# A change to a kernel

A Trainium2 kernel in raw Bass. Each change is traced through the code before it is run; then its result is given, and at the end why.

## The inputs

From the reference program:

~~~python
kernel_name = 'mk_early_fusion_d1_tok_img512_r4_da2f59'
~~~

The reference program's inputs, by name, type and shape:

~~~text
x: float32 [128, 3, 196, 196]
txt: float32 [128, 128, 128]
L0_tok_W: float32 [128, 588]
L0_tok_b: float32 [128]
L0_tok_token: float32 [1, 128]
L0_tok_pos: float32 [197, 128]
L0_attn_Wk: float32 [128, 32]
L0_attn_bk: float32 [32]
L0_attn_Wq: float32 [128, 32]
L0_attn_bq: float32 [32]
L0_attn_Wv: float32 [128, 128]
L0_attn_bv: float32 [128]
L0_attn_set_weights: float32 [4]
L0_attn_pos_freqs: float32 [8]
L0_attn_Wg: float32 [128, 128]
L0_attn_bg: float32 [128]
L0_attn_pos_weight: float32 [1]
L0_attn_Wo: float32 [128, 128]
L0_attn_bo: float32 [128]
L0_ffn_gate_w: float32 [64, 128]
L0_ffn_w1: float32 [64, 128, 64]
L0_ffn_w3: float32 [64, 128, 64]
L0_ffn_w2: float32 [64, 64, 128]
L0_ffn_sw1: float32 [128, 128]
L0_ffn_sw3: float32 [128, 128]
L0_ffn_sw2: float32 [128, 128]
~~~

## The kernel

This version passes the check below. Parts that the changes do not touch are left out, as marked.

~~~python
from contextlib import ExitStack
import numpy as np
import concourse.bass as bass
from concourse import mybir
F32 = mybir.dt.float32
BF16 = mybir.dt.bfloat16
I32 = mybir.dt.int32
U32 = mybir.dt.uint32
ALU = mybir.AluOpType
ACT = mybir.ActivationFunctionType
AX = mybir.AxisListType
B, C, H, G = 128, 3, 196, 14
P = H // G
D = 128
NIMG = G * G + 1
NTXT = 128
L = NIMG + NTXT
# ... lines 18 to 20 left out
PAIRS = B // 2
TILE = 128
TILES = [(0, TILE), (TILE, NIMG - TILE), (NIMG, NTXT)]
NT = len(TILES)
T1 = TILES[1][1]
BELOW = [L - i * TILE for i in range(NT)]
BEGIN = [sum(BELOW[0:i]) for i in range(NT + 1)]
CP = C * P
XW = G * H
PATCHES = G * G
CHUNKS = [(0, 5), (5, 5), (10, 4)]
COPIES = 3
SHIFT = 5
KROWS = COPIES * CP
# ... lines 35 to 38 left out
SPARE = 4 * TILE
# ... lines 40 to 51 left out
for _n, _w in (("ident", 128), ("pos", L), ("tok", 2 * NT), ("sel", SETS), ("query", 1), ("key", 1), ("delta", 2), ("dpos", 1),
# ... lines 53 to 57 left out
def constants():
# ... lines 59 to 63 left out
    put("ident", np.eye(128))
# ... lines 65 to 68 left out
    q1 = np.arange(TILE, L)[None, :]
    m1 = p + TILE <= q1
    q2 = np.arange(2 * TILE, L)[None, :]
    m2 = (p + NIMG <= q2) & (p + NIMG >= 2 * TILE)
    mask = np.concatenate([m0, m1, m2], 1).astype(np.float32)
    n = np.concatenate([invn[:, i * TILE:L] for i in range(NT)], 1)
# ... lines 75 to 83 left out
    put("dump", TOKENS + p + TILE * np.arange(4)[None, :])
    put("empty", TOKENS + (8 * p + np.arange(8)[None, :]) % SPARE)
    return t
BEHIND = 2
class Pair:
    def __init__(self, c):
        self.c = c
    def back(self, n):
        return Pair(self.c - n)
    @property
    def u(self):
        return self.c % 2
    @property
    def x(self):
        return self.c % 4
    def runs(self, more=0):
        return 0 <= self.c < PAIRS + more
    def count(self):
        return self.c + 1
    def uses(self, of):
        return self.c // of + 1
LATER = tuple(range(8, PAIRS, 11))[0:5]
def later(pair):
# ... lines 107 to 112 stand in the diff
def wait(eng, sem, pair, back):
    q = pair.back(back)
    if q.runs():
        eng.wait_ge(sem, q.count())
def wait_dma(eng, sems, pair, each, back=0):
    q = pair.back(back)
    if q.runs():
        n = len(sems)
        eng.wait_ge(sems[q.c % n], q.uses(n) * (16 * each))
class Experts:
    def __init__(self, j, m):
        self.j, self.m = j, m
    def number(self):
        return self.j * 4 + self.m
    def next(self):
        return Experts(self.j, self.m + 1)
    @property
    def u(self):
        return self.m % 2
    @property
# ... lines 133 to 139 left out
def wait_expert(eng, sem, pair, back=0, each=1):
    n = pair.number() + (1 - back)
    if not pair.fixed() or n > 0:
        eng.wait_ge(sem, n * each)
def is_first(pair):
    return pair.fixed() and pair.number() == 0
def is_last(pair):
    return pair.fixed() and pair.number() == E // 2 - 1
def program(nc, t, out, slots_d):
    ctx = ExitStack()
    with ctx:
# ... lines 151 to 160 left out
        ident = cst("ident")
        w_tok = sb("w_tok", [KROWS, SHIFT, D])
# ... lines 163 to 165 left out
        pos_t = sb("pos_t", [D, NIMG])
# ... lines 167 to 177 left out
        sw1 = sb("sw1", [D, D])
        sw3 = sb("sw3", [D, D])
# ... lines 180 to 192 left out
        img = sb("img", [128, 2 * XW + XW + 2 * 2 * SHIFT * PATCHES])
        raw = img[0:2 * CP, 0:2 * XW].rearrange("p (u w) -> p u w", u=2)
        cols = img[0:2 * CP, 2 * XW:3 * XW].rearrange("p (b t) -> p b t", b=P)
        xk = img[0:KROWS, 3 * XW:].rearrange("p (u s m t) -> p u s m t", u=2, s=2, m=SHIFT)
        h_t = sb("h_t", [D, 2, 2 * TILE])
# ... lines 198 to 221 left out
        x2_t = sb("x2_t", [D, 2, L])
# ... lines 223 to 227 left out
        both = sb("both", [128, 2 * NT + 1, E], BF16)
# ... lines 229 to 244 left out
        sl = sb("sl", [D, 2, L])
        su = sb("su", [D, 2, L])
# ... lines 247 to 252 left out
        x2_l = sb("x2_l", [D, len(LATER), 2, L])
        rows_l = sb("rows_l", [128, len(LATER) - 1, 2 * NT, D])
        def rows_of(i):
            if i < len(LATER) - 1:
# ... lines 257 to 259 left out
        def columns_of(pair):
            return x2_l[:, LATER.index(pair.c)] if later(pair) else x2_t
# ... lines 262 to 273 left out
        xe_t = part(2, 4 * TILE)
# ... lines 275 to 287 left out
        emate = sb("emate", [128, 4])
        ekept = sb("ekept", [128, 4])
        edump = sb("edump", [128, 4])
        emove = sb("emove", [128, 4])
        etokf = sb("etokf", [128, 2, 4])
        etok = sb("etok", [128, 4, 4], I32)
        ye = part(4, 4, D)
        ysum = part(4, 4, D)
        mate = sb("mate", [128, 4, 4, CAP])
        bank = ctx.enter_context(nc.psum_tensor("bank", [128, 8, 512], F32))
        s_const, s_wload, s_init, s_small = sem("s_const"), sem("s_wload"), sem("s_init"), sem("s_small")
        s_zero = sem("s_zero")
        l_rows, l_f1, l_f3, l_sl = sem("l_rows"), sem("l_f1"), sem("l_f3"), sem("l_sl")
        l_su, l_o, l_fin, l_store = sem("l_su"), sem("l_o"), sem("l_fin"), sem("l_store")
        s_late, s_wtok = sem("s_late"), sem("s_wtok")
        s_pre_v, s_pre_a, s_pre_p, s_pre_pe = sem("s_pre_v"), sem("s_pre_a"), sem("s_pre_p"), sem("s_pre_pe")
        s_setup, s_mask, s_wraw = sem("s_setup"), sem("s_mask"), sem("s_wraw")
        s_xin, s_txt, s_store = sems("s_xin"), sems("s_txt"), sems("s_store")
        s_scat = [sem(f"s_scat{x}") for x in range(4)]
        s_spread = [sems(f"s_spread{n}") for n in range(COPIES)]
# ... lines 308 to 314 stand in the diff
        enames = """e_tr e_xt e_z e_silu e_g e_y0 e_sel e_wd e_wm e_w e_cur e_ya e_yb e_comb e_sum
            e_rows e_prep e_psum e_same e_pm e_place e_mate e_mt e_kept e_move e_tok""".split()
        X = {n: sem(n) for n in enames}
        e_load = [sem(f"e_load{i}") for i in range(4)]
        e_add = sems("e_add")
        block = ctx.enter_context(nc.Block())
        N_W = 5
        N_SMALL = 4
        N_LATE = 4 + 2 + 6 + 3
        def first_columns(eng, n):
            b0, count = CHUNKS[n]
            return eng.tensor_copy(cols[:, b0:b0 + count, :], raw[:, 0, :].rearrange("p (t b) -> p b t", b=P)[:, b0:b0 + count, :])
        colr = lambda n: t[n].rearrange("(h o) -> h o", o=1)
        row = lambda n, w: t[n].rearrange("(o h) -> o h", o=1).to_broadcast([128, w])
        @block.sync
        def _(sp):
            def empty_slots(n):
                pieces = SLOTS // 1024
                if n == 0:
                    sp.wait_ge(s_pre_p, 3)
# ... lines 335 to 350 left out
            def text(q):
                wait(sp, S["v_hb"], q, 2)
                txt = t["txt"][2 * q.c:2 * q.c + 2]
                sp.dma_start(h[:, q.u, :, 2, :], txt.rearrange("s p d -> p s d")).then_inc(s_txt[q.u], 16)
            def spread(q, n):
                b0, nb = CHUNKS[n]
                for i in range(2):
                    sp.dma_start(xk[n * CP:(n + 1) * CP, q.u, i, 0:nb, :], cols[i * CP:(i + 1) * CP, b0:b0 + nb, :])\
# ... lines 359 to 368 left out
            def store(q):
                sp.wait_ge(S["v_fin"], q.count())
# ... lines 371 to 374 left out
            def load_later():
                sp.wait_ge(s_init, 16 * (SLOTS // 1024 + 1))
                for i, c in enumerate(LATER):
# ... lines 378 to 380 left out
                    for x, (t0, _) in enumerate(TILES):
                        sp.dma_start(f[:, x], o[t0:t0 + TILE]).then_inc(l_rows, 16)
            def body(k):
                n3 = k.back(-3)
                n2 = k.back(-2)
                n1 = k.back(-1)
                p3 = k.back(3)
                if n1.runs():
                    if not first(n1):
# ... lines 390 to 398 left out
                if n2.runs():
                    if not first(n2):
                        spread_2(n2)
                    if not first(n2):
                        spread_1(n2)
                    if not first(n2):
# ... lines 405 to 411 left out
            sp.dma_start(pos_raw[:, 0, :], t["L0_tok_pos"][0:TILE, :]).then_inc(s_wload, 16)
            sp.dma_start(pos_raw[0:T1, 1, :], t["L0_tok_pos"][TILE:NIMG, :]).then_inc(s_wload, 16)
# ... lines 414 to 453 left out
        def _(pool):
# ... lines 455 to 462 left out
            pool.wait_ge(s_const, 16)
            g.tensor_copy(init_rows[:, :, T_COL], cst("empty")).then_inc(s_pre_p, 1)
            pool.wait_ge(s_pre_p, 3)
            def rstd(q):
                pool.wait_ge(S["v_ve"], q.count())
                half = 0 if q.runs() else 2 * NT
                g.tensor_tensor(out=rs[:, q.u, half:], in0=ve[:, q.u, half:], in1=neg_half[:, half:], op=ALU.pow).then_inc(S["p_rs"], 1)
            def ready(q):
                if first(q):
                    pool.wait_ge(s_init, 16 * (SLOTS // 1024 + 1))
                pool.wait_ge(S["v_slot"], q.count())
            def scatter(q, part):
                i = part % NT
                nt = TILES[i][1]
                for r in range(TOPK):
                    g.indirect_dma_start(
                        out=slots_d, out_offset=bass.IndirectOffsetOnAxis(
                            ap=slot[0:nt, q.x, r, part:part + 1], axis=0),
                        in_=xs[0:nt, q.x, part, :], in_offset=None, bounds_check=SLOTS - 1,
# ... lines 482 to 487 stand in the diff
                    scatter(p8, 0)
                    scatter(p8, 1)
                    scatter(p8, 2)
                if p4.runs(BEHIND):
                    rstd(p4)
# ... lines 493 to 498 stand in the diff
                pool.wait_ge(s_store[u], 16 * NT * (PAIRS // 2))
            pool.wait_ge(l_store, 16 * NT * len(LATER))
            last_row = pool.to_reg(TOKENS + SPARE - 1)
            def add(q):
                for e, ready in enumerate(("e_ya", "e_yb")):
                    wait_expert(pool, X[ready], q)
                    wait_expert(pool, e_add[e], q, 1, 32)
                    for m in (2 * e, 2 * e + 1):
                        g.indirect_dma_start(
                            out=out, out_offset=bass.IndirectOffsetOnAxis(ap=etok[:, q.load, m:m + 1], axis=0),
                            in_=ysum[:, q.load, m, :], in_offset=None, bounds_check=last_row,
                            compute_op=ALU.add).then_inc(e_add[e], 16)
            expert_pairs(pool, add)
            for e in range(2):
                pool.wait_ge(e_add[e], (E // 2) * 32)
        @block.scalar
        def _(act):
            a = nc.scalar
            def turn_columns(q, n):
# ... lines 518 to 537 left out
            def late_loads():
# ... lines 539 to 543 left out
                for name, dst in (("L0_attn_Wv", wv), ("L0_attn_Wg", wg), ("L0_attn_Wo", wo), ("L0_ffn_sw1", sw1),
                                  ("L0_ffn_sw3", sw3), ("L0_ffn_sw2", sw2)):
# ... lines 546 to 554 left out
            for i in range(2):
                act.dma_start(xk[CP:2 * CP, 0, i, 0:count, :], cols[i * CP:(i + 1) * CP, b0:b0 + count, :]).then_inc(s_spread[1][0], 16)
# ... lines 557 to 567 left out
            def normal_2(z):
                act.wait_ge(S["v_nb"], z.back(-BEHIND).count())
                wait_dma(act, s_scat, z, 4 * NT, 4)
                m = z.back(-BEHIND)
# ... lines 572 to 587 left out
            def shared_silu(z):
                act.wait_ge(S["pe_f1a"], z.count())
                if later(z):
                    a.activation(sl[:, 0, 0:TILE], bank[:, 0, 0:TILE], ACT.Silu).then_inc(S["a_sl"], 1)
                else:
                    a.activation(sl[:, :, :], bank[:, 0:2, 0:L], ACT.Silu).then_inc(S["a_sl"], 1)
            def columns_1(k):
                act.wait_ge(S["pe_tx"], k.count())
                if first(k):
# ... lines 597 to 602 left out
            def angles(k):
                act.wait_ge(S["pe_k"], k.count())
                a.activation(ph_t[:, :], bank[:, 3, 0:L], ACT.Tanh, bias=bkq[:, :]).then_inc(S["a_th"], 1)
            def distance(k):
                act.wait_ge(S["a_th"], k.count())
# ... lines 608 to 621 left out
            def gate(k):
                act.wait_ge(S["pe_g"], k.count())
                wait(act, S["v_u"], k, 1)
                a.activation(gt[:, :, :], bank[:, 4:6, 0:L], ACT.Tanh, bias=bg_half[:, :], scale=0.5)\
                    .then_inc(S["a_g"], 1)
# ... lines 627 to 630 left out
            def body(k):
                n1 = k.back(-1)
                p1 = k.back(1)
                p2 = k.back(2)
                p3 = k.back(3)
                p4 = k.back(4)
# ... lines 637 to 641 left out
                if p2.runs():
                    weighted_halves(p2)
# ... lines 644 to 673 left out
            def store_later(i):
                act.wait_ge(l_fin, i + 1)
                c = LATER[i]
# ... lines 677 to 680 left out
            for i in range(len(LATER)):
                act.wait_ge(l_f1, i + 1)
                if i == 0:
                    act.wait_ge(S["v_fin"], PAIRS)
                else:
                    act.wait_ge(l_su, i)
                a.activation(sl[:, :, :], bank[:, 1:3, 0:L], ACT.Silu).then_inc(l_sl, 1)
                if i > 1:
                    store_later(i - 2)
            for i in range(len(LATER) - 2, len(LATER)):
# ... lines 691 to 700 left out
        def _(pe):
            mm = nc.tensor.matmul
            tr = nc.tensor.transpose
            pe.wait_ge(s_const, 16)
            pe.wait_ge(s_pre_v, 1)
            for m in range(SHIFT):
                ins = tr(bank[0:KROWS, (4, 6)[m // 4], (m % 4) * D:(m % 4 + 1) * D], w_pad[:, m, :], ident)
            ins.then_inc(s_pre_pe, 1)
            pe.wait_ge(s_wload, 16 * N_W)
            tr(bank[:, 0, 0:TILE], pos_raw[:, 0, :], ident)
            tr(bank[:, 0, TILE:NIMG], pos_raw[0:T1, 1, :], ident[0:T1, 0:T1])
            tr(bank[:, 1, 0:E], gate_raw[:, :], ident[0:E, 0:E]).then_inc(s_pre_pe, 1)
            def position_products():
                pe.wait_ge(s_pre_a, 3)
                mm(bank[:, 2, 0:L], feat[:, 0:TILE], feat[:, :], start=True, stop=True)
                mm(bank[:, 7, 0:L - TILE], feat[:, TILE:2 * TILE], feat[:, TILE:L], start=True, stop=False,
                   skip_group_check=True)
                mm(bank[:, 7, BELOW[1]:BELOW[1] + BELOW[2]], feat[:, NIMG:L], feat[:, 2 * TILE:L], start=False, stop=True,
                   skip_group_check=True).then_inc(s_pre_pe, 1)
            def token(k):
# ... lines 721 to 732 stand in the diff
                pe.wait_ge(S["v_v"], y.count())
                for s in range(2):
                    ins = mm(bank[:, 4 + s, 0:L], wg[:, :], x_t[:, s, :], start=True, stop=True)
                ins.then_inc(S["pe_g"], 1)
            def token_rows(k):
                pe.wait_ge(S["v_ht"], k.count())
                for s in range(2):
                    for i in range(2):
# ... lines 741 to 750 stand in the diff
                ins.then_inc(S["pe_o"], 1)
            def scores(y):
                pe.wait_ge(S["a_qs"], y.count())
                pe.wait_ge(S["v_w"], y.count())
                wait(pe, S["a_sl"], y, 2)
                for i, (t0, _) in enumerate(TILES):
                    for s in range(2):
                        r = slice(64 * s, 64 * s + 64)
                        b = (6, 1)[s]
                        at = 0 if i < 2 else BELOW[1]
                        dst = bank[:, b + (i > 0), at:at + BELOW[i]]
                        ins = mm(dst, kq[r, y.u, 0, t0:t0 + TILE], kq[r, y.u, 1, i * TILE:L], start=(i < 2), stop=(i != 1),
                                 skip_group_check=True)
# ... lines 764 to 769 stand in the diff
                halves = bank[:, 0, 0:2 * NT * E].rearrange("p (j i e) -> p j i e", i=2, e=E)
                mm(halves[:, :, 1, :], ones[:, :], both[:, 0:2 * NT, :].rearrange("p (j i) e -> p j i e", i=2)[:, :, 0, :],
                   start=False, stop=False)
                for j in range(NT):
                    c = 2 * j + 2
                    ins = mm(bank[:, 0, c * E:n * E], ones[:, :], two[:, j:j + 1, :].to_broadcast([128, n - c, E]),
                             start=False, stop=(j == NT - 1))
                ins.then_inc(S["pe_pf"], 1)
            def position_out(y, s):
                for i in range(NT):
                    ins = mm(bank[:, 6 + s, i * TILE:L], v[:, y.u, s, i, :], pos_a[:, BEGIN[i]:BEGIN[i + 1]],
                             start=(i == 0), stop=(i == NT - 1))
                ins.then_inc(S[f"pe_pa{s}"], 1)
            def position_out_0(y):
                wait(pe, S["a_lg"], y, 2)
                position_out(y, 0)
            def position_out_1(y):
                position_out(y, 1)
            def phase_out(y, s):
                flat = a_t[:, s].rearrange("p a l -> p (a l)")
                for i in range(NT):
                    ins = mm(bank[:, 6 + s, i * TILE:L], v[:, y.u, s, i, :], flat[:, BEGIN[i]:BEGIN[i + 1]],
                             start=(i == 0), stop=(i == NT - 1))
                ins.then_inc(S[f"pe_ta{s}"], 1)
            def phase_out_0(y):
                pe.wait_ge(S["v_ma"], y.count())
                phase_out(y, 0)
            def phase_out_1(y):
                phase_out(y, 1)
            def transpose_2(z):
                pe.wait_ge(S["a_x2"], z.count())
                wait(pe, S["a_xt"], z, -2)
                for s in range(2):
                    for i, (t0, nt) in enumerate(TILES):
# ... lines 804 to 832 stand in the diff
                if first(k):
                    pe.wait_ge(s_setup, 1)
                for s in range(2):
                    for i, (t0, nt) in enumerate(TILES):
                        ins = tr(bank[:, 1 + s, t0:t0 + nt], xh[0:nt, s * NT + i, :], ident[0:nt, 0:nt])
                ins.then_inc(S["pe_tx"], 1)
            def logit_rows(z):
                pe.wait_ge(S["a_lgt"], z.count())
                for i, (t0, _) in enumerate(TILES):
                    ins = tr(bank[:, 6, i * TILE:(i + 1) * TILE], lg_t[:, t0:t0 + TILE], ident)
                ins.then_inc(S["pe_lg"], 1)
            def project(y):
                pe.wait_ge(S["v_tot"], y.count())
                for s in range(2):
                    for i, (t0, _) in enumerate(TILES):
                        ins = mm(bank[:, s, i * D:(i + 1) * D], tot[:, s, t0:t0 + TILE], wo[:, :], start=True, stop=True)
                ins.then_inc(S["pe_wo"], 1)
            def values(k):
                pe.wait_ge(S["a_xt"], k.count())
                wait(pe, S["v_fin"], k, 3)
                for s in range(2):
                    for i, (t0, _) in enumerate(TILES):
                        ins = mm(bank[:, 4 + s, i * D:(i + 1) * D], x_t[:, s, t0:t0 + TILE], wv[:, :], start=True, stop=True)
                ins.then_inc(S["pe_v"], 1)
            def angles(k):
                wait(pe, S["a_h"], k, -1)
                for s in range(2):
                    ins = mm(bank[64 * s:64 * s + 64, 3, 0:L], wkq[:, :], x_t[:, s, :], start=True, stop=True)
                ins.then_inc(S["pe_k"], 1)
            def body(k):
                p1 = k.back(1)
                p2 = k.back(2)
                p3 = k.back(3)
                p4 = k.back(4)
                if p3.runs():
                    project(p3)
                if p4.runs():
                    logit_rows(p4)
# ... lines 871 to 888 stand in the diff
                    counts(p4)
                    shared_out(p4)
                if k.runs():
                    token_rows(k)
                if p1.runs():
                    transpose_1(p1)
                if p2.runs():
                    phase_out_0(p2)
                    phase_out_1(p2)
                if p3.runs():
                    transpose_2(p3)
                if p1.runs():
                    values(p1)
                    angles(p1)
                if p3.runs():
                    logits(p3)
            steps(body, 0, 4)
            def later_hidden(i):
                if i == 0:
                    pe.wait_ge(S["a_lgt"], PAIRS)
                    pe.wait_ge(S["v_fin"], PAIRS)
                else:
                    pe.wait_ge(l_sl, i)
                for s in range(2):
                    ins = mm(bank[:, 1 + s, 0:L], sw1[:, :], x2_l[:, i, s, :], start=True, stop=True)
# ... lines 914 to 916 left out
                for s in range(2):
                    ins = mm(bank[:, 3 + s, 0:L], sw3[:, :], x2_l[:, i, s, :], start=True, stop=True)
                ins.then_inc(l_f3, 1)
            def later_out(i):
# ... lines 921 to 925 left out
                for s in range(2):
                    for x, (t0, _) in enumerate(TILES):
                        ins = mm(bank[:, 6 + s, x * D:(x + 1) * D], su[:, s, t0:t0 + TILE], sw2[:, :], start=True, stop=True)
                ins.then_inc(l_o, 1)
            later_hidden(0)
            for i in range(1, len(LATER)):
                later_hidden(i)
                later_out(i - 1)
            later_out(len(LATER) - 1)
            pe.wait_ge(l_fin, len(LATER))
            def turn(q):
                pe.wait_ge(e_load[q.load], (q.j + (q.m // 4 + 1)) * 64)
                wait_expert(pe, X["e_xt"], q, 2)
                for i in range(4):
                    ins = tr(bank[:, q.u, i * TILE:(i + 1) * TILE], rows[:, q.load, i, 0:D], ident)
                ins.then_inc(X["e_tr"], 1)
            def hidden(q):
                wait_expert(pe, X["e_xt"], q)
                wait_expert(pe, X["e_g"], q, 2)
                for i in range(2):
                    for e in range(2):
                        ins = mm(bank[64 * e:64 * e + 64, 2 + q.u, i * CAP:(i + 1) * CAP],
# ... lines 948 to 950 left out
            def result(q):
# ... lines 952 to 955 left out
                for i in range(2):
                    for e in range(2):
                        r = slice(64 * e, 64 * e + 64)
                        ins = mm(bank[:, 4 + 2 * e + q.u, i * D:(i + 1) * D], ge[r, q.u, i * TILE:(i + 1) * TILE],
                                 w2[r, q.load, :], start=True, stop=True)
                ins.then_inc(X["e_y0"], 1)
            def combine(q, back):
                u, b = (q.m - back) % 2, (q.m - back) % 4
                wait_expert(pe, X["e_mt"], q, back)
                wait_expert(pe, X["e_tok"], q, back)
                wait_expert(pe, X["e_yb"], q, back + 2)
                wait_expert(pe, X["e_ya"], q, back + 1)
                last = is_last(q) and back == 0
                for e, to in ((0, 6 + u), (1, 4 + (1 - u)))[0:1 if last else 2]:
                    for i in range(2):
                        for m in (2 * e, 2 * e + 1):
                            ins = mm(bank[:, to, CAP + i * D:CAP + (i + 1) * D], mate[:, b, m, i * TILE:(i + 1) * TILE],
# ... lines 973 to 989 left out
        def _(dve):
            vv = nc.vector
            TS, TT, STT = vv.tensor_scalar, vv.tensor_tensor, vv.scalar_tensor_tensor
# ... lines 993 to 998 left out
            vv.memset(h_t[:, :, NIMG:2 * TILE], 0.0)
# ... lines 1000 to 1020 left out
            for m in range(SHIFT):
                ins = vv.tensor_copy(w_tok[:, m, :], bank[0:KROWS, (4, 6)[m // 4], (m % 4) * D:(m % 4 + 1) * D])
            ins.then_inc(s_wtok, 1)
            dve.wait_ge(s_pre_pe, 2)
            TS(pos_t[:, 1:NIMG], bank[:, 0, 1:NIMG], b_col[:, :], None, ALU.add)
            for s in range(2):
                TS(h_t[:, s, 0:1], bank[:, 0, 0:1], tok_col[:, :], None, ALU.add)
# ... lines 1028 to 1032 left out
            link(TS(ph[:, 0, :], l_row, freq[:, :], TWO_PI, ALU.mult, ALU.mult))
            link(TS(ph[:, 1, :], ph[:, 0, :], float(1 / (2 * np.pi)), None, ALU.mult))
            link(TS(ph[:, 2, :], ph[:, 1, :], ROUND, None, ALU.add))
            link(TS(ph[:, 1, :], ph[:, 2, :], -ROUND, None, ALU.add))
            link(STT(ph[:, 2, :], ph[:, 1, :], -TP1, ph[:, 0, :], ALU.mult, ALU.add))
            link(STT(ph[:, 3, :], ph[:, 1, :], -TP2, ph[:, 2, :], ALU.mult, ALU.add))
            link(STT(ph[:, 2, :], ph[:, 1, :], -TP3, ph[:, 3, :], ALU.mult, ALU.add))
            link(TS(ph[:, 0, :], ph[:, 2, :], cst("dpos", 40), None, ALU.subtract))
            link(STT(ph[:, 3, :], ph[:, 0, :], -1.0, ph[:, 0, :], ALU.mult, ALU.max))
            link(TS(ph[:, 2, :], ph[:, 3, :], -1.0, float(np.pi / 2), ALU.mult, ALU.add))
# ... lines 1043 to 1045 left out
            link(TS(setx[:, 2 * SETS:3 * SETS], setx[:, SETS:2 * SETS], wcol[:, 3:4], None, ALU.mult))
            link(TT(setx[:, 3 * SETS:4 * SETS], setx[:, 2 * SETS:3 * SETS], cst("sel"), ALU.mult))
# ... lines 1048 to 1050 left out
            def finish_setup():
# ... lines 1052 to 1054 left out
                TS(bg_half[:, :], bg_col[:, :], 0.5, None, ALU.mult)
                dve.wait_ge(s_pre_pe, 3)
                link(STT(pos_a[:, 0:L], bank[:, 2, 0:L], wcol[:, 6:7], cst("maskn")[:, 0:L], ALU.mult, ALU.mult))
                link(STT(pos_a[:, L:], bank[:, 7, 0:BELOW[1] + BELOW[2]], wcol[:, 6:7], cst("maskn")[:, L:], ALU.mult, ALU.mult))
                vv.memset(wcol[:, 7:8], 0.0).then_inc(s_setup, 1)
            def moments(q):
                wait(dve, S["v_st1"], q, 0)
                wait(dve, S["v_st2"], q, 2)
                TT(ms[:, q.u], st[:, q.u, :, 1], st[:, q.u, :, 4], ALU.add)
                TT(dm[:, :], st[:, q.u, :, 1], st[:, q.u, :, 4], ALU.subtract)
                TT(m2[:, :], st[:, q.u, :, 2], st[:, q.u, :, 5], ALU.add).then_inc(S["v_mm"], 1)
            def square(q):
                dve.wait_ge(S["v_mm"], q.count())
                TT(dd[:, :], dm[:, :], dm[:, :], ALU.mult).then_inc(S["v_dd"], 1)
            def total(q):
                dve.wait_ge(S["v_dd"], q.count())
                STT(vs[:, :], dd[:, :], D / 4.0, m2[:, :], ALU.mult, ALU.add).then_inc(S["v_vs"], 1)
            def scaled(q):
                dve.wait_ge(S["v_vs"], q.count())
                TS(ve[:, q.u], vs[:, :], 1.0 / D, LN_EPS, ALU.mult, ALU.add).then_inc(S["v_ve"], 1)
            def bias_scale(q):
                dve.wait_ge(S["p_rs"], q.count())
                half = 0 if q.runs() else 2 * NT
# ... lines 1078 to 1084 stand in the diff
                    finish_setup()
            def indices(w):
                dve.wait_ge(S["v_imax"], w.count())
                TT(xs[:, w.x, :, E_COL:E_COL + 2], topi[:, :, 0:2],
                   cst("absent").rearrange("p (t o) -> p t o", o=1).to_broadcast([128, 2 * NT, 2]), ALU.add).then_inc(S["v_idx"], 1)
            def one_hot(w):
                dve.wait_ge(S["v_idx"], w.count())
                for r in range(2):
                    ins = TT(hot[:, r, :, :], cst("iota")[:, 0:E].rearrange("p (o e) -> p o e", o=1).to_broadcast([128, 2 * NT, E]),
                             xs[:, w.x, :, E_COL + r:E_COL + r + 1].to_broadcast([128, 2 * NT, E]), ALU.is_equal)
                ins.then_inc(S["v_hot"], 1)
            def either(w):
                dve.wait_ge(S["v_hot"], w.count())
                TT(both[:, 0:2 * NT, :], hot[:, 0, :, :], hot[:, 1, :, :], ALU.add).then_inc(S["v_both"], 1)
            def block_pairs(w):
                dve.wait_ge(S["v_both"], w.count())
                pairs = both[:, 0:2 * NT, :].rearrange("p (j i) e -> p j i e", i=2)
                TT(two[:, :, :], pairs[:, :, 0, :], pairs[:, :, 1, :], ALU.add).then_inc(S["v_bp"], 1)
            def image_stats(k):
                dve.wait_ge(S["a_h"], k.count())
# ... lines 1105 to 1107 left out
            def add_shared(w):
                dve.wait_ge(S["pe_o"], w.count())
                wait_dma(dve, s_store, w, NT, 2)
                if later(w):
                    vv.tensor_copy(fin[:, w.u], h2[:, w.u]).then_inc(S["v_fin"], 1)
                    return
                TT(fin[:, w.u].rearrange("p (s t) d -> p s (t d)", s=2), bank[:, 4:6, 0:NT * D],
                   h2[:, w.u].rearrange("p (s t) d -> p s (t d)", s=2), ALU.add).then_inc(S["v_fin"], 1)
            def mask(y, s, done, b):
                TT(a_t[:, s, 0, :], bank[:, b, 0:L], cst("maskn")[:, 0:L], ALU.mult)
                n = BELOW[1] + BELOW[2]
                TT(a_t[:, s, 1, 0:n], bank[:, b + 1, 0:n], cst("maskn")[:, L:], ALU.mult).then_inc(S[done], 1)
# ... lines 1120 to 1124 left out
            def running(w):
                dve.wait_ge(S["pe_pf"], w.count())
                prev, now = carry[:, 1 - w.u, :], carry[:, w.u, :]
                TT(cnt[:, :, :], bank[:, 0, 0:2 * NT * E].rearrange("p (t e) -> p t e", e=E),
                   prev.rearrange("p (o e) -> p o e", o=1).to_broadcast([128, 2 * NT, E]), ALU.add)
                TT(now, bank[:, 0, 2 * NT * E:(2 * NT + 1) * E], prev, ALU.add).then_inc(S["v_cnt"], 1)
            def pick(w):
                dve.wait_ge(S["v_cnt"], w.count())
                for r in range(2):
                    ins = TT(picked[:, r, :, :], hot[:, r, :, :], cnt[:, :, :], ALU.mult)
# ... lines 1135 to 1139 left out
            def over_full(w):
# ... lines 1141 to 1143 left out
                TS(over[:, :, :], place, CAP - 0.5, FAR, ALU.is_gt, ALU.mult)
                STT(slotf[:, :, :], expert, float(CAP), place, ALU.mult, ALU.add).then_inc(S["v_over"], 1)
            def slots(w):
                dve.wait_ge(S["v_over"], w.count())
                TT(slot[:, w.x, :, :], slotf[:, :, :], over[:, :, :], ALU.add).then_inc(S["v_slot"], 1)
            def text_stats(q):
                wait_dma(dve, s_txt, q, 1)
                for i in (2, NT + 2):
                    ins = vv.bn_stats(st[:, q.u, i, :], h[:, q.u, i // NT, i % NT, :])
            def weigh_position(y):
                dve.wait_ge(S["a_g"], y.count())
                dve.wait_ge(S["pe_pa0"], y.count())
                STT(gpos[:, :, :], gt[:, :, :], -1.0, bank[:, 6:8, 0:L], ALU.add, ALU.mult).then_inc(S["v_w"], 1)
            def weigh_sets(y):
                dve.wait_ge(S["pe_ta1"], y.count())
                STT(gsets[:, :, :], gt[:, :, :], 1.0, bank[:, 6:8, 0:L], ALU.add, ALU.mult).then_inc(S["v_u"], 1)
            def mix(y):
                dve.wait_ge(S["v_u"], y.count())
                TT(tot[:, :, :], gsets[:, :, :], gpos[:, :, :], ALU.subtract).then_inc(S["v_tot"], 1)
            def residual(k):
                TT(hbo[:, k.u], h[:, k.u].rearrange("p s t d -> p (s t) d"), xh[:, :, :], ALU.add).then_inc(S["v_hb"], 1)
            def residual_bias(k):
                TT(hbo[:, k.u], hbo[:, k.u], bo_row[:, :].rearrange("p (o d) -> p o d", o=1).to_broadcast([128, 2 * NT, D]),
                   ALU.add)
            def shared_product(z):
# ... lines 1169 to 1175 stand in the diff
                for i in range(2 * NT):
                    ins = vv.max(top[:, i, :], lg[:, i, :])
                ins.then_inc(S["v_max"], 1)
            def second_rows(y):
                dve.wait_ge(S["pe_wo"], y.count())
                TT(h2[:, y.u].rearrange("p (s t) d -> p s (t d)", s=2), bank[:, 0:2, 0:NT * D],
                   hbo[:, y.u].rearrange("p (s t) d -> p s (t d)", s=2), ALU.add).then_inc(S["v_h2"], 1)
            def low_high(z):
                dve.wait_ge(S["v_max"], z.count())
                TS(lo[:, :, :], top[:, :, 0:2], -1.0, None, ALU.min)
                TS(hi[:, :, :], top[:, :, 0:2], -1.0, None, ALU.max).then_inc(S["v_lohi"], 1)
            def second_stats(y):
                dve.wait_ge(S["v_h2"], y.count())
                for i in range(2 * NT):
                    ins = vv.bn_stats(st[:, y.back(-BEHIND).u, 2 * NT + i, :], h2[:, y.u, i, :])
                ins.then_inc(S["v_st2"], 1)
            def top_indices(z):
                for i in range(2 * NT):
                    ins = vv.max_index(topi[:, i, :], top[:, i, :], lg[:, i, :])
                ins.then_inc(S["v_imax"], 1)
# ... lines 1196 to 1198 left out
            def score_low(z):
                dve.wait_ge(S["a_small"], z.count())
                STT(sgl[:, :, :], rlo[:, :, :], 0.5 / SIG_M1, slo[:, :, :], ALU.mult, ALU.mult)
            def score(z):
                STT(sg[:, :, :], thi[:, :, :], 1.0, sgl[:, :, :], ALU.add, ALU.mult).then_inc(S["v_sg"], 1)
            def score_sum(z):
                dve.wait_ge(S["v_sg"], z.count())
                STT(ssum[:, :], sg[:, :, 0], 1e-20, sg[:, :, 1], ALU.add, ALU.add)
            def score_inverse(z):
                vv.reciprocal(sinv[:, :], ssum[:, :]).then_inc(S["v_sinv"], 1)
            def gate_weights(z):
                dve.wait_ge(S["v_sinv"], z.count())
                for r in range(2):
                    ins = STT(xs[:, z.x, :, W_COL + r], sg[:, :, r], ROUTE, sinv[:, :], ALU.mult, ALU.mult)
            def value_rows(k):
                dve.wait_ge(S["pe_v"], k.count())
                TT(v[:, k.u], bank[:, 4:6, 0:NT * D].rearrange("p s (t d) -> p s t d", d=D),
                   bv_row[:, :].rearrange("p (a b d) -> p a b d", a=1, b=1).to_broadcast([128, 2, NT, D]), ALU.add)\
                    .then_inc(S["v_v"], 1)
            def body(k):
                p1 = k.back(1)
                p2 = k.back(2)
                p3 = k.back(3)
                p4 = k.back(4)
                if p2.runs():
                    value_rows(p2)
                    residual(p2)
                if p1.runs():
                    image_stats(p1)
                if p3.runs():
                    second_rows(p3)
                if p4.runs():
                    top_values(p4)
                if p3.runs():
                    second_stats(p3)
                if p1.runs(BEHIND):
                    moments(p1)
                if p4.runs():
                    low_high(p4)
                if p1.runs(BEHIND):
                    square(p1)
                    total(p1)
                    scaled(p1)
                if p4.runs():
# ... lines 1243 to 1250 stand in the diff
                if p1.runs(BEHIND):
                    bias_scale(p1)
                if k.runs():
# ... lines 1254 to 1264 stand in the diff
                    mask_0(p2)
                if p4.runs():
                    running(p4)
                    score_sum(p4)
                    pick(p4)
                    add_shared(p4)
                    places(p4)
                    score_inverse(p4)
                    over_full(p4)
                    gate_weights(p4)
                    slots(p4)
                if p2.runs():
                    weigh_sets(p2)
                    mix(p2)
            steps(body, 0, 4)
            def later_product(i):
                dve.wait_ge(l_f3, i + 1)
                dve.wait_ge(l_sl, i + 1)
                if i == 0:
                    dve.wait_ge(S["pe_o"], PAIRS)
                else:
                    dve.wait_ge(l_o, i)
                TT(su[:, :, :], sl[:, :, :], bank[:, 3:5, 0:L], ALU.mult).then_inc(l_su, 1)
            def later_sum(i):
                dve.wait_ge(l_o, i + 1)
                r = rows_of(i).rearrange("p (s t) d -> p s (t d)", s=2)
                TT(r, bank[:, 6:8, 0:NT * D], r, ALU.add).then_inc(l_fin, 1)
            later_product(0)
            dve.wait_ge(l_rows, 16 * NT * len(LATER))
            for i in range(1, len(LATER)):
                later_product(i)
                later_sum(i - 1)
            later_sum(len(LATER) - 1)
            def prepare(q):
# ... lines 1299 to 1303 left out
                TT(esum[:, :], col(E_COL), col(E_COL + 1), ALU.add).then_inc(X["e_sum"], 1)
                TT(ewd[:, :], col(W_COL), col(W_COL + 1), ALU.subtract).then_inc(X["e_wd"], 1)
                TT(epd[:, :], col(P_COL + 1), col(P_COL), ALU.subtract)
                wait_expert(dve, X["e_cur"], q)
                TT(esel[:, :], col(E_COL), ecur[:, u, :], ALU.is_equal).then_inc(X["e_sel"], 1)
                wait_expert(dve, X["e_sum"], q)
                STT(edif[:, :], ecur[:, u, :], -2.0, esum[:, :], ALU.mult, ALU.add).then_inc(X["e_psum"], 1)
                wait_expert(dve, X["e_wd"], q)
                wait_expert(dve, X["e_sel"], q)
                TT(epm[:, :], esel[:, :], epd[:, :], ALU.mult).then_inc(X["e_pm"], 1)
                TT(ewm[:, :], esel[:, :], ewd[:, :], ALU.mult).then_inc(X["e_wm"], 1)
                wait_expert(dve, X["e_psum"], q)
                TS(esame[:, :], edif[:, :], 1.0, -1000.0, ALU.is_equal, ALU.mult).then_inc(X["e_same"], 1)
                wait_expert(dve, X["e_pm"], q)
                TT(eplace[:, :], epm[:, :], col(P_COL), ALU.add).then_inc(X["e_place"], 1)
                wait_expert(dve, X["e_wm"], q)
                TT(ew[:, u, :], ewm[:, :], col(W_COL + 1), ALU.add).then_inc(X["e_w"], 1)
                TT(edump[:, :], cst("dump")[:, 0:4], col(T_COL), ALU.subtract)
# ... lines 1322 to 1331 left out
                TT(emove[:, :], ekept[:, :], edump[:, :], ALU.mult).then_inc(X["e_move"], 1)
                wait_expert(dve, X["e_move"], q)
                TT(etokf[:, u, :], emove[:, :], col(T_COL), ALU.add).then_inc(X["e_prep"], 1)
            def gated(q):
                wait_expert(dve, X["e_silu"], q)
                wait_expert(dve, X["e_y0"], q, 2)
                TT(ge[:, q.u, :], ae[:, q.u, :], bank[:, 2 + q.u, CAP:2 * CAP], ALU.mult).then_inc(X["e_g"], 1)
            def weighted(q):
# ... lines 1340 to 1343 left out
                for i in range(4):
                    TS(ye[:, q.load, i, :], bank[:, 4 + 2 * (i // 2) + q.u, (i % 2) * D:(i % 2 + 1) * D],
                       ew[:, q.u, i:i + 1], None, ALU.mult)
                wait_expert(dve, X["e_prep"], q)
                vv.tensor_copy(etok[:, q.load, :], etokf[:, q.u, :]).then_inc(X["e_tok"], 1)
            def finish_even(q):
# ... lines 1350 to 1354 left out
                TT(ysum[:, q.load, 0:2, :], bank[:, 4 + q.u, CAP:CAP + 2 * D].rearrange("p (i d) -> p i d", d=D),
                   ye[:, q.load, 0:2, :], ALU.add).then_inc(X["e_ya"], 1)
            def finish_odd(q, back):
                u, b = (q.m - back) % 2, (q.m - back) % 4
                wait_expert(dve, X["e_comb"], q, back)
                TT(ysum[:, b, 2:4, :], bank[:, 6 + u, CAP:CAP + 2 * D].rearrange("p (i d) -> p i d", d=D),
# ... lines 1361 to 1397 left out
~~~

## The check

Each version is built for the chip and then run in the instruction-level simulator with its race detector on. The run must end, and the outputs must be finite and agree with the reference within bounds. A version can fail by a data race, a semaphore race, a deadlock, NaN or inf, wrong values, a read of memory that it has not written, or a refusal by the build. The simulator fills memory that was never written with NaN and refuses most reads of bytes that still belong to an earlier tile. The race detector takes semaphore waits and drains, with what follows from them, as order. Queue order serves between TensorE's matmuls and transposes, except in the row-tile case below; on another engine it does not order a compute instruction's write after an earlier compute instruction's read, whatever the distance. It also counts as data races, when nothing orders them, two engines on one PSUM bank and 32-partition quadrant, reads included; two matmuls from different row tiles of one tiling mode into one bank and quadrant; and two Pool instructions in which different Q7 cores both read or both write the same 16 partitions, the cores being counted from each operand's start partition. A wait on an engine's compute instruction covers its earlier compute instructions. Most reads of SBUF or PSUM bytes last written under another tensor's name are refused, padding included.

## Change 1, to the kernel above

~~~diff
--- before.py
+++ after.py
@@ -107,6 +107,8 @@
     return pair.c in LATER
 def first(pair):
     return pair.c == 0
+def products(pair):
+    return pair.count() - sum(c <= pair.c for c in LATER)
 def steps(body, begin, end):
     for k in range(begin, PAIRS + end):
         body(Pair(k))
@@ -308,7 +310,7 @@
         names = """pe_tok pe_th pe_tx pe_k pe_v pe_g pe_sc pe_pf pe_pa0 pe_pa1 pe_ta0 pe_ta1 pe_tx2 pe_f1a  pe_lgt  pe_f3b pe_lg pe_wo pe_o
             v_ht  v_st1 v_mm v_dd v_vs v_ve v_nb v_v v_ma v_mb v_w v_u v_tot v_hb  v_h2 v_st2
              v_max v_lohi v_imax v_idx v_hot v_both v_bp v_cnt v_pick v_place v_over v_slot v_fin
-              v_sg  v_sinv
+              v_sg  v_sinv v_su
             a_d0 a_d1 a_d2 a_h a_xh a_xt a_th a_abs a_sin a_qs a_g a_x2 a_x2t a_lgt a_sl a_lg a_small
             p_rs""".split()
         S = {n: sem(n) for n in names}
@@ -482,6 +484,7 @@
                         oob_is_err=False).then_inc(s_scat[q.x], 16)
             def body(k):
                 p4 = k.back(4)
+                p5 = k.back(5)
                 p8 = k.back(8)
                 if p8.runs():
                     ready(p8)
@@ -493,6 +496,9 @@
                 if p8.runs():
                     scatter(p8, 3)
                     scatter(p8, 4)
+                if p5.runs():
+                    pool.wait_ge(S["pe_wo"], p5.count())
+                if p8.runs():
                     scatter(p8, 5)
             steps(body, 4, 8)
             for u in range(2):
@@ -721,12 +727,12 @@
                 wait_dma(pe, s_spread[0], k, 2)
                 wait_dma(pe, s_spread[1], k, 2)
                 wait_dma(pe, s_spread[2], k, 2)
-                wait(pe, S["a_g"], k, 2)
+                wait(pe, S["a_th"], k, 2)
                 if first(k):
                     pe.wait_ge(s_wtok, 1)
                 for m in range(SHIFT):
                     r = slice(0, KROWS if m + (COPIES - 1) * SHIFT < P else KROWS - CP)
-                    ins = mm(bank[:, 5, 0:2 * PATCHES], w_tok[r, m, :], xk[r, k.u, :, m, :],
+                    ins = mm(bank[:, 3, 0:2 * PATCHES], w_tok[r, m, :], xk[r, k.u, :, m, :],
                              start=(m == 0), stop=(m == SHIFT - 1))
                 ins.then_inc(S["pe_tok"], 1)
             def gates(y):
@@ -741,10 +747,10 @@
                         ins = tr(bank[:, 3, (2 * s + i) * D:(2 * s + i + 1) * D], h_t[:, s, i * TILE:(i + 1) * TILE], ident)
                 ins.then_inc(S["pe_th"], 1)
             def shared_out(w):
-                wait(pe, S["v_ht"], w, -4)
                 if later(w):
                     tr(bank[:, 4, 0:TILE], ident, ident).then_inc(S["pe_o"], 1)
                     return
+                pe.wait_ge(S["v_su"], products(w))
                 for s in range(2):
                     for i, (t0, _) in enumerate(TILES):
                         ins = mm(bank[:, 4 + s, i * D:(i + 1) * D], su[:, s, t0:t0 + TILE], sw2[:, :], start=True, stop=True)
@@ -764,6 +770,8 @@
                 ins.then_inc(S["pe_sc"], 1)
             def counts(w):
                 pe.wait_ge(S["v_bp"], w.count())
+                if not w.back(-2).runs():
+                    pe.wait_ge(S["a_sl"], w.count())
                 flat = both[:, :, :].rearrange("p t e -> p (t e)")
                 n = 2 * NT + 1
                 mm(bank[:, 0, 0:n * E], below[:, :], flat, start=True, stop=False)
@@ -804,29 +812,33 @@
                         ins = tr(bank[:, 1 + s, t0:t0 + nt], xs[0:nt, z.x, s * NT + i, 0:D], ident[0:nt, 0:nt])
                 ins.then_inc(S["pe_tx2"], 1)
             def shared_3b(z):
-                wait(pe, S["v_fin"], z, 1)
-                wait(pe, S["a_g"], z, -2)
                 if later(z):
-                    tr(bank[:, 4, 0:TILE], ident, ident).then_inc(S["pe_f3b"], 1)
+                    wait(pe, S["v_fin"], z, 1)
+                    wait(pe, S["a_g"], z, -2)
+                    tr(bank[:, 5, 0:TILE], ident, ident).then_inc(S["pe_f3b"], 1)
                 else:
-                    mm(bank[:, 4, 0:L], sw3[:, :], x2_t[:, 1, :], start=True, stop=True).then_inc(S["pe_f3b"], 1)
+                    mm(bank[:, 5, 0:L], sw3[:, :], x2_t[:, 1, :], start=True, stop=True).then_inc(S["pe_f3b"], 1)
             def shared_1a(z):
-                if later(z):
-                    tr(bank[:, 0, 0:TILE], ident, ident).then_inc(S["pe_f1a"], 1)
-                else:
-                    mm(bank[:, 0, 0:L], sw1[:, :], x2_t[:, 0, :], start=True, stop=True).then_inc(S["pe_f1a"], 1)
+                wait(pe, S["v_h2"], z, -1)
+                if not z.back(-1).runs():
+                    wait(pe, S["v_fin"], z, 1)
+                if not later(z):
+                    mm(bank[:, 0, 0:L], sw1[:, :], x2_t[:, 0, :], start=True, stop=True)
             def logits(z):
                 pe.wait_ge(S["a_x2t"], z.count())
                 for s in range(2):
                     ins = mm(bank[E * s:E * s + E, 2, 0:L], gate_t[:, :], columns_of(z)[:, s, :], start=True, stop=True)
                 ins.then_inc(S["pe_lgt"], 1)
             def shared_1b(z):
-                wait(pe, S["v_h2"], z, -1)
-                if not later(z):
-                    mm(bank[:, 1, 0:L], sw1[:, :], x2_t[:, 1, :], start=True, stop=True)
+                if later(z):
+                    tr(bank[:, 0, 0:TILE], ident, ident).then_inc(S["pe_f1a"], 1)
+                else:
+                    mm(bank[:, 1, 0:L], sw1[:, :], x2_t[:, 1, :], start=True, stop=True).then_inc(S["pe_f1a"], 1)
             def shared_3a(z):
                 if not later(z):
-                    mm(bank[:, 3, 0:L], sw3[:, :], x2_t[:, 0, :], start=True, stop=True)
+                    wait(pe, S["v_fin"], z, 1)
+                    wait(pe, S["a_g"], z, -2)
+                    mm(bank[:, 4, 0:L], sw3[:, :], x2_t[:, 0, :], start=True, stop=True)
             def transpose_1(k):
                 pe.wait_ge(S["a_xh"], k.count())
                 wait(pe, S["v_mb"], k, 1)
@@ -871,18 +883,18 @@
                 if p2.runs():
                     gates(p2)
                     position_out_1(p2)
+                if k.runs():
+                    token(k)
+                    if first(k):
+                        position_products()
                 if p4.runs():
+                    shared_1a(p4)
                     shared_1b(p4)
                 if p2.runs():
                     position_out_0(p2)
                 if p4.runs():
                     shared_3a(p4)
                     shared_3b(p4)
-                    shared_1a(p4)
-                if k.runs():
-                    token(k)
-                    if first(k):
-                        position_products()
                 if p2.runs():
                     scores(p2)
                 if p4.runs():
@@ -1078,7 +1090,7 @@
                 STT(nb[:, q.u, half:], ms[:, q.u, half:], -0.5, rs[:, q.u, half:], ALU.mult, ALU.mult).then_inc(S["v_nb"], 1)
             def token_sum(k):
                 dve.wait_ge(S["pe_tok"], k.count())
-                TT(h_t[:, :, 1:NIMG], bank[:, 5, 0:2 * PATCHES].rearrange("p (s t) -> p s t", s=2),
+                TT(h_t[:, :, 1:NIMG], bank[:, 3, 0:2 * PATCHES].rearrange("p (s t) -> p s t", s=2),
                    pos_t[:, 1:NIMG].rearrange("p (o t) -> p o t", o=1).to_broadcast([D, 2, PATCHES]), ALU.add)\
                     .then_inc(S["v_ht"], 1)
                 if first(k):
@@ -1169,7 +1181,7 @@
                 dve.wait_ge(S["pe_f3b"], z.count())
                 dve.wait_ge(S["a_sl"], z.count())
                 if not later(z):
-                    TT(su[:, :, :], sl[:, :, :], bank[:, 3:5, 0:L], ALU.mult)
+                    TT(su[:, :, :], sl[:, :, :], bank[:, 4:6, 0:L], ALU.mult).then_inc(S["v_su"], 1)
             def top_values(z):
                 dve.wait_ge(S["a_lg"], z.count())
                 TS(xs[:, z.x, :, T_COL], xs[:, z.x, :, T_COL], 8.0 * L, None, ALU.add)
@@ -1243,8 +1255,6 @@
                     top_indices(p4)
                     score_reciprocal(p4)
                     indices(p4)
-                if p2.runs():
-                    weigh_position(p2)
                 if p4.runs():
                     one_hot(p4)
                     score_low(p4)
@@ -1254,11 +1264,15 @@
                     text_stats(k)
                 if p4.runs():
                     either(p4)
-                    shared_product(p4)
+                if k.runs():
+                    token_sum(k)
+                if p4.runs():
                     block_pairs(p4)
                     score(p4)
-                if k.runs():
-                    token_sum(k)
+                if p2.runs():
+                    weigh_position(p2)
+                if p4.runs():
+                    shared_product(p4)
                 if p2.runs():
                     residual_bias(p2)
                     mask_1(p2)
~~~

### Trace

1. The hunks in order.
 - `products(pair)`: number of non-later pairs up to and including this one.
 - `v_su`: one new semaphore.
 - Pool body: `p5`, a wait on `pe_wo` of p5, then `scatter(p8, 5)` under its own test.
 - `token`: bank 5 becomes bank 3, and the wait on `a_g` becomes one on `a_th`, both of k-2.
 - `shared_out`: the wait on `v_ht` goes, and one on `v_su` comes.
 - `counts`: a tail wait on `a_sl`.
 - `shared_3b`, `shared_1a`, `shared_1b`, `shared_3a`: the third-weight products move from banks 3,4 to 4,5. `pe_f1a` now comes from 1b. Waits move.
 - PE body: `token` moves ahead, and 1a and 1b go before 3a and 3b.
 - DVE: `token_sum` reads bank 3, `shared_product` reads 4:6 and raises `v_su`, and the calls are reordered.

2. New PE order in trip k by bank: project(p3) 0,1; logit_rows(p4) 6; gates(p2) 4,5; position_out_1 7; token(k) 3; 1a 0; 1b 1; position_out_0 6; 3a 4; 3b 5; scores(p2) 6,7,1,2; counts 0; shared_out 4,5; token_rows 3; transpose_1 1,2; phase_out 6,7; transpose_2 1,2; values(p1) 4,5; angles(p1) 3; logits(p3) 2.

3. Banks 0 and 1 for `shared_1a`: is project's output still being read? `second_rows(p3)` reads banks 0:2 and raises `v_h2`, and 1a of z=k-4 waits `v_h2` of z+1, which is p3. For z=63 there is no such pair, and `wait(pe, S["v_fin"], z, 1)` asks for 63. `add_shared(62)` follows `running(62)` on DVE, so the last bank 0 reader is covered. Bank 1 then last held transpose_2(63), and `logits(63)` had waited `a_x2t`. Both banks close.

4. The silu output `sl`: does ACT overwrite it while DVE still multiplies pair z-1? `shared_silu` waits `pe_f1a`. That increment now follows a wait on `v_h2(p3)`, whose instruction sits in DVE trip k after `shared_product` of trip k-1. For the last pair, `v_fin(62)` does the same. This closes. A later pair still increments `pe_f1a` once, by the bank 0 transpose, after 1a's wait.

5. Bank 0 in `counts`: silu must have read it. In trips with p2 running, `scores(p2)` waits `a_sl` of p2-2, which is p4. For w=62 and 63 scores does not run, and the added `if not w.back(-2).runs()` waits `a_sl(w)`. This closes.

6. Banks 4 and 5: gates(p2) wrote them earlier in the same trip. 3a waits `a_g` of z+2, which is p2, so ACT has read them. The earlier chain is values (waits `v_fin` of k-4), then `v_v`, then gates. At z=62 and 63 the `a_g` wait disappears, but `v_fin(z-1)` covers the last reader. Non-later 3b follows 3a in the queue. Later 3b carries both waits itself. No later pair lies in the tail, since LATER is 8,19,30,41,52.

7. `shared_out` overwrites banks 4,5 and reads `su`. For w=7, products is 8. For w=8 it is 8, but that branch returns before the wait. For w=9 it is 10-1=9, and `v_su` has then risen for 0..7 and 9, nine times. At w=63 it is 64-5=59. The counts match and no value comes early. In the later branch only bank 4 is written, after 3b's `a_g` wait; DVE reads nothing there. The next write of `su` waits `pe_f3b`, issued after the preceding shared_out; the Trainium skill says matmuls complete in program order. This closes.

8. Bank 3 in steady state: token(k) waits `a_th` of k-2. angles(k-2) ran in trip k-1 after waiting `a_h` of k-1, so both the token_rows(k-1) read and the tanh read are over. token_rows(k) waits `v_ht(k)`, so `token_sum` has read bank 3. The later phase writes banks 3,4 after `v_fin` of all pairs; tanh(63) precedes `a_qs(63)`, which scores awaited.

9. Bank 3 at k=1: token(1) asks for `a_th` of -1, which does not run, and angles did not run in trip 0. So the printed PE lines do not wait for ACT's copy of token_rows(0). Formerly bank 3 was next written in trip 1 by token_rows(1), behind `v_ht(1)`, and DVE's `image_stats(0)` had waited `a_h(0)` before that. The other path into token(1) is the three `s_spread` waits of pair 1. Their data comes from `turn_columns` on ACT. The ACT body names `n1`, which suggests that pair 1 is turned in ACT trip 0. If one of those turns follows the copy of pair 0, the DMA's wait carries the order; otherwise bank 3 would be raced. The ACT body order is left out, so this remains an open risk, neither shown nor closed.

10. DVE reorder. Does `score` lose an ordering against `score_low`'s `sgl`? `block_pairs` waits `v_both`, raised by `either` after `score_low`, and still precedes `score`. `weigh_position` writes `gpos`, read last by mix(p3); `second_rows` waited `pe_wo(p3)`, which follows `v_tot`. `mix` waits `v_u`, after `gpos`. `h_t` is rewritten after `pe_tok(k)`, behind token_rows(k-1) on PE. All close. `su` is one DVE write from one PSUM input and one SBUF input, which is legal.

11. Deadlock: PE token needs only the spreads and tanh of trip k-1. DVE `token_sum` needs `pe_tok`, now issued before 1a. 1a needs `v_h2`, early on DVE. `weigh_position` needs `pe_pa0` and `a_g`, both produced before scores blocks on `v_w`. `shared_product` needs `pe_f3b`, before scores in the queue, and `a_sl`, which scores already demanded. shared_out then waits `v_su`, and no edge returns to it. This closes on the printed order.

12. Pool: body k waits `pe_wo(k-5)`, project of PE trip k-2. The next body's rstd(k-3) is needed by `bias_scale` in DVE trip k-2, while project(k-5) needs `v_tot` from trip k-3 alone. `normal_2(z)` waits the scatter of z-4, in pool body z+4, held by `pe_wo(z-1)` of PE trip z+2; it serves trip z+3. There is no cycle. In bodies 69 to 71 p5 is past the end and the wait drops, while `scatter(p8, 5)` still runs, so the count of scatters is unchanged.

13. Weighing: every printed count and bank reuse closes except the second trip of bank 3. That is the riskiest new access, and only the column turns behind `s_spread` can order it. The tails of counts and 1a were given explicit waits and those hold. The printed lines show no certain fault, so the forecast is a pass, with a PSUM race at k=1 as the main alternative.

Verdict before the run: it passes the check (chance of passing: 60 in 100).

### Result

The version passed the check. It also gave the right result on a Trainium2 chip.

## Why change 1 passed

A near version failed with a data race:

~~~text
PsumBankConflict: PSUM bank conflict (core 0): PE WRITE(bank) and the earlier Activation READ(bank) both use PSUM bank 0, partitions 0-31, and nothing orders them: the earlier instruction is Activation instruction #2124 and engine PE is only synchronized with Activation instructions through #2123.
Prior Instruction I-7858 : ACT Activation wait:S[pe_f1a]>=63 out=[dt.float32@sl_set:[[650, 128], [1, 650]]] in=[dt.float32@bank_set:[[4096, 128], [512, 2], [1, 325]], 0, 1, 0] func=ActivationFunctionType.Silu  update:S[a_sl]++1
[cut]
~~~

From that version to this one:

~~~diff
--- before.py
+++ after.py
@@ -771,4 +771,6 @@
             def counts(w):
                 pe.wait_ge(S["v_bp"], w.count())
+                if not w.back(-2).runs():
+                    pe.wait_ge(S["a_sl"], w.count())
                 flat = both[:, :, :].rearrange("p t e -> p (t e)")
                 n = 2 * NT + 1
@@ -819,4 +821,6 @@
             def shared_1a(z):
                 wait(pe, S["v_h2"], z, -1)
+                if not z.back(-1).runs():
+                    wait(pe, S["v_fin"], z, 1)
                 if not later(z):
                     mm(bank[:, 0, 0:L], sw1[:, :], x2_t[:, 0, :], start=True, stop=True)
~~~

The weakest place is the tail of `counts`, which writes bank 0 where Silu reads `bank[:, 0:2, 0:L]`. `block_pairs` used to follow `shared_product`, which waits `a_sl`. So counts' wait on `v_bp` also covered Silu's read. The change puts `shared_product` after `block_pairs`, and `v_bp` no longer covers it.

In steady state `scores(p2)` precedes `counts(p4)` on PE, and its `wait(pe, S["a_sl"], y, 2)` names the same pair. For w=62 and 63, pairs 64 and 65 do not exist and scores is skipped. There `pe.wait_ge(S["a_sl"], w.count())` restores the order.

The near version lacks that wait. Its message names a PE write on bank 0 against the Activation Silu behind `pe_f1a>=63`, which is pair 62, and PE is synchronized only through the preceding Activation instruction. The PE instruction is not printed; it is likely the first matmul of `counts(62)`, the next bank 0 write after Silu.

The deciding rule is in the stated check and the message, and the Trainium skill agrees: two engines on one bank and 32-partition quadrant must be ordered, reads included.

The trace in hindsight. Step 5 decided it: it found that `scores` carries `a_sl` for p4 and drops out at w=62 and 63. It did not say that the swap of `shared_product` and `block_pairs` is what removed the older cover.

Step 11 is false where it says "PE token needs only the spreads and tanh of trip k-1": the first trip also runs `pe.wait_ge(s_wtok, 1)`. The deadlock finding stands.

Step 9 rested on left-out ACT lines, and step 13 on the same guess about column turns. The pass settles that bank 3 at k=1 is ordered for the detector, though the ordering line is not printed. Step 8's order of tanh before `a_qs` also leans on left-out lines.

To carry over. When a change reorders calls on one engine, list which waits other engines inherited through the old order, and check the last trips, where a neighbouring stage that carries the replacement wait no longer runs.
